# A change to a kernel

A Trainium2 kernel in raw Bass. Each change is traced through the code before it is run; then its result is given, and at the end why.

## The inputs

From the reference program:

~~~python
kernel_name = 'mk_seq_preln_d1_jaxref_r8_8eff33'
~~~

The reference program's inputs, by name, type and shape:

~~~text
L0_attn_x: float32 [8, 256, 128]
L0_attn_Wq: float32 [128, 128]
L0_attn_bq: float32 [128]
L0_attn_Wk: float32 [128, 128]
L0_attn_bk: float32 [128]
L0_attn_Wv: float32 [128, 128]
L0_attn_bv: float32 [128]
L0_attn_Wo: float32 [128, 128]
L0_attn_bo: float32 [128]
L0_ffn_w_router: float32 [128, 8]
L0_ffn_w1: float32 [8, 128, 512]
L0_ffn_b1: float32 [8, 512]
L0_ffn_w2: float32 [8, 512, 128]
L0_ffn_b2: float32 [8, 128]
~~~

## The kernel

This version passes the check below. Parts that the changes do not touch are left out, as marked.

~~~python
import concourse.bass as bass
from concourse import mybir
from contextlib import ExitStack
BATCHES, T, D = 8, 256, 128
HEADS, HD = 16, 8
TILES = T // 128
TOKENS = BATCHES * T
EXPERTS, HIDDEN, TOPK = 8, 512, 2
CAPACITY = int(1.5 * 4 * 256 * TOPK / EXPERTS)
SLOT_TILES = CAPACITY // 128
CHUNKS = HIDDEN // 128
SLOTS = EXPERTS * CAPACITY
ROW = D + 2
NOWHERE = 1 << 20
EPS = 1e-5
HALF = HEADS // 2
PART_ROWS = 96
SCORE_ROWS = PART_ROWS + 2
W_Q, W_K, W_QS, W_KS, W_V, W_O, W_R = 0, 128, 256, 384, 512, 640, 768
W_BIAS = W_R + EXPERTS
W_BV = W_BIAS + 4
W_COLS = W_BV + 1
C_ID, C_COS, C_SIN, C_UP, C_IOTA = 0, 128, 128 + T, 128 + 2 * T, 256 + 2 * T
C_TOK = C_IOTA + TILES * TOPK * EXPERTS
C_COLS = C_TOK + TILES
V_STEP = 265
V_BASE = [V_STEP * i - 9 * (i % 2) for i in range(4)]
V_COLS = 4 * V_STEP
FIRST, LAST = 1, 4
LOGITS, POS = 256, 320
XT_H = 1
SEAM = 8
DVE_LINKS, POOL_LINKS = 28, 6
class Count:
    def __init__(self, per_round):
        self.value, self.offset, self.per_round = 0, 0, per_round
    def in_loop(self):
        return not isinstance(self.offset, int)
    def next(self):
        self.value += 1
        return self.value + self.offset
def build(nc, x, wts, cst, bo, w1, b1, w2, b2, out, rows):
    fp32, fp32r, bf16 = mybir.dt.float32, mybir.dt.float32r, mybir.dt.bfloat16
    i32, u32 = mybir.dt.int32, mybir.dt.uint32
    ALU, ACT, AX = mybir.AluOpType, mybir.ActivationFunctionType, mybir.AxisListType
    ctx = ExitStack()
    with ctx:
        def sb(name, shape, dt=fp32):
            return ctx.enter_context(nc.sbuf_tensor(name, shape, dt))
        def sem(name):
            return ctx.enter_context(nc.semaphore(name))
        bank = [ctx.enter_context(nc.psum_tensor(f"bank{i}", [128, 512], fp32)) for i in range(8)]
        score_ps, max_ps, pv_ps = bank[0:2], bank[2:4], bank[4]
        psA, psB, psC = bank[5], bank[6], bank[7]
        W = sb("W", [128, W_COLS])
        C = sb("C", [128, C_COLS])
# ... lines 57 to 60 left out
        before = sb("before", [128, 128], bf16)
        every = sb("every", [128, 128], bf16)
        minus_half = sb("minus_half", [128, TILES])
        blank = sb("blank", [128, SLOTS // 256, ROW])
        ident = C[:, C_ID:C_ID + 128]
        def logits(t):
            return psC[:, LOGITS + EXPERTS * t:LOGITS + EXPERTS * t + EXPERTS]
# ... lines 68 to 77 left out
        QK = [sb(f"QK{p}", [SCORE_ROWS, HEADS, 2, T], fp32r) for p in range(2)]
        VA = sb("VA", [128, 2, V_COLS])
        negmax = sb("negmax", [128, 2, TILES, HALF])
        mparts = sb("mparts", [128, 2, TILES, 2, HALF], fp32r)
        mT = sb("mT", [2 * HALF, 2, T], fp32r)
        P = sb("P", [128, 8, 2 * T])
        O = sb("O", [128, 2, T])
        rsum = sb("rsum", [128, TILES * 8, 2])
        On = sb("On", [128, TILES, D])
        OT = sb("OT", [128, T])
        xres = sb("xres", [128, TILES, D])
        xbias = sb("xbias", [128, TILES, D])
        x1 = sb("x1", [128, TILES, D])
        stats2 = sb("stats2", [128, TILES, 6])
        mv2 = sb("mv2", [128, TILES, 2])
        rstd2 = sb("rstd2", [128, TILES])
        pay = sb("pay", [128, 2, TOPK, TILES, ROW])
        xn2T = sb("xn2T", [128, T])
        best = sb("best", [128, TILES, 8])
        besti = sb("besti", [128, TILES, 8], u32)
        choice = sb("choice", [128, TILES, TOPK])
        gap = sb("gap", [128, TILES])
        e2 = sb("e2", [128, TILES])
        den = sb("den", [128, TILES])
        onehot = sb("onehot", [128, TILES, TOPK, EXPERTS])
        chosen = sb("chosen", [128, TILES, EXPERTS], bf16)
        seen = sb("seen", [128, TILES + 1, EXPERTS], bf16)
        hit = sb("hit", [128, TILES, TOPK, EXPERTS])
        slot = sb("slot", [128, TILES, TOPK])
        over = sb("over", [128, TILES, TOPK])
        base = sb("base", [128, TILES, TOPK])
        dest = sb("dest", [128, 2, TILES, TOPK], i32)
        tok = sb("tok", [128, TILES])
        w1s = sb("w1s", [128, 2, HIDDEN])
# ... lines 112 to 125 left out
        stats1_ok, xn1_ok = sem("stats1_ok"), sem("xn1_ok")
        xT_ps, xT_ok, qk_ps, qs_ps, qk_ev, qs_ev = (sem(n) for n in ("xT_ps", "xT_ok", "qk_ps", "qs_ps", "qk_ev", "qs_ev"))
        v_ps, v_ok, rope_ok, hi_ok, parts_ok = (sem(n) for n in ("v_ps", "v_ok", "rope_ok", "hi_ok", "parts_ok"))
        moved = [sem("moved0"), sem("moved1")]
        max_ps_ok, max_ok, mparts_ok, mT_ps, mT_ok = (sem(n) for n in ("max_ps_ok", "max_ok", "mparts_ok", "mT_ps", "mT_ok"))
        max_in = [sem("max_in0"), sem("max_in1")]
        score_ok, prob_ok, pv_ok, O_ok = sem("score_ok"), sem("prob_ok"), sem("pv_ok"), sem("O_ok")
        Otr_ok, On_ok, OT_ps, OT_ok, y_ok = (sem(n) for n in ("Otr_ok", "On_ok", "OT_ps", "OT_ok", "y_ok"))
        xbias_ok, x1_ok, rstd1_ok, rstd2_ok, xn2_ok = (
            sem(n) for n in ("xbias_ok", "x1_ok", "rstd1_ok", "rstd2_ok", "xn2_ok"))
        tail_dma = sem("tail_dma")
        xn2T_ps, xn2T_ok, logit_ok, gap_ok, e2_ok, chosen_ok = (
            sem(n) for n in ("xn2T_ps", "xn2T_ok", "logit_ok", "gap_ok", "e2_ok", "chosen_ok"))
        pos_ok, slot_ok, pay_ok, rows2_ok = (sem(n) for n in ("pos_ok", "slot_ok", "pay_ok", "rows2_ok"))
        sent = [sem("sent0"), sem("sent1")]
        w_in, xe_in = [sem(f"w_in{n}") for n in range(2)], [sem(f"xe_in{n}") for n in range(4)]
        xeT_ps, xeT_ok, h_ps, hA_ok, hV_ok, ye_ps, yb_ok, yg_ok, added = (
            sem(n) for n in ("xeT_ps", "xeT_ok", "h_ps", "hA_ok", "hV_ok", "ye_ps", "yb_ok", "yg_ok", "added"))
        dve_chain, pool_chain = sem("dve_chain"), sem("pool_chain")
        dve_passed, pool_passed = sem("dve_passed"), sem("pool_passed")
        def steps(engine, late, early, count=None):
            rounds = (LAST - FIRST + 1) // 2
            for s in range(-4, FIRST):
                late(s, s)
                early(s + 1, s + 1)
            before_loop = count.value if count else 0
            with engine.Fori(0, rounds) as i:
                round_of[0] = i
                if count:
                    count.offset = i * count.per_round
                for j in range(2):
                    late(FIRST + 2 * i + j, FIRST + j)
                    early(FIRST + 2 * i + j + 1, FIRST + j + 1)
            round_of[0] = 0
            if count:
                assert count.value - before_loop == count.per_round, count.value - before_loop
                count.offset, count.value = 0, before_loop + rounds * count.per_round
            for s in range(LAST + 1, BATCHES + 1):
                late(s, s)
                early(s + 1, s + 1)
        def by_heads(heads):
            return (lambda s, k: heads(s, k, range(SEAM, HEADS))), (lambda s, k: heads(s, k, range(SEAM)))
        def live(like, b):
            return 0 <= like + b < BATCHES
        round_of = [0]
        def pair(s, k, b):
            return (k + b) // 2 + 1 + round_of[0]
        def atleast(engine, semaphore, value, like):
            assert like or isinstance(round_of[0], int)
            if like > 0:
                engine.wait_ge(semaphore, value)
        def apart(engine, passed):
            if not isinstance(round_of[0], int):
                engine.sem_inc(passed, 1)
        free_from_start = {"pe": (Otr_ok, OT_ps), "dve": (x1_ok, slot_ok), "pool": (xbias_ok, pay_ok)}
        block = ctx.enter_context(nc.Block())
        @block.sync
        def _(sp):
            def x_rows(b):
                return x[bass.ds(b * T, T), :].rearrange("(t p) d -> p t d", p=128)
            sp.dma_start(xin[:, 0], x_rows(0)).then_inc(x_in[0], 16)
# ... lines 187 to 192 left out
            def load_expert(e, j):
                sp.dma_start(w1s[:, j], w1[bass.ds(e * D, D), :]).then_inc(w_in[j], 16)
                sp.dma_start(w2s[:, j], w2[bass.ds(e * HIDDEN, HIDDEN), :].rearrange("(c p) d -> p c d", p=128)
                             ).then_inc(w_in[j], 16)
                sp.dma_start(b1s[:, j], b1[bass.ds(e * 128, 128), :]).then_inc(w_in[j], 16)
                sp.dma_start(b2s[:, j], b2[bass.ds(e, 1), :].rearrange("a d -> (a d)").partition_broadcast(128)
                             ).then_inc(w_in[j], 16)
            def moves(s, k):
                def move(half, b, kb):
                    p = kb % 2
                    if isinstance(b, int) and b < 2:
                        sp.wait_ge(zero_ok[p], half + 1)
                    atleast(sp, score_ok, (b - 2) * HEADS + (half + 1) * HALF, kb - 1)
                    sp.wait_ge(parts_ok, b + 1)
                    a, z = 64 * half, 64 * half + 64
                    for n, (lo, st) in enumerate([(0, 2), (0, 3), (1, 1)]):
                        sp.dma_start(QK[p][n * HD:(n + 1) * HD, half * HALF:(half + 1) * HALF].bitcast(fp32),
                                     parts[a:z, p, lo:lo + st + 1:st, :].bitcast(fp32)).then_inc(moved[half], 16)
                def move_max(half, b, kb):
                    p = kb % 2
                    sp.wait_ge(mT_ok, 2 * b + half + 1)
                    sp.dma_start(QK[p][PART_ROWS:SCORE_ROWS, half * HALF:(half + 1) * HALF, 0].bitcast(fp32),
                                 mT[:, half].bitcast(fp32)).then_inc(max_in[half], 16)
                return move, move_max
            def early(s, k):
                move, move_max = moves(s, k)
                if live(k, -1):
                    sp.wait_ge(xbias_ok, s)
                    sp.dma_start(xres[:], x_rows(s - 1)).then_inc(tail_dma, 16)
                if live(k, 1):
                    move(1, s + 1, k + 1)
                if live(k, 0):
                    move_max(1, s, k)
            def late(s, k):
                move, move_max = moves(s, k)
                if 1 <= k + 3 < BATCHES:
                    atleast(sp, xn1_ok, s + 2, k + 2)
                    sp.dma_start(xin[:, (k + 3) % 2], x_rows(s + 3)).then_inc(x_in[(k + 3) % 2], 16)
                if live(k, 2):
                    move(0, s + 2, k + 2)
                if live(k, 1):
                    move_max(0, s + 1, k + 1)
                if live(k, -1):
                    sp.wait_ge(x1_ok, s + 1)
                    sp.dma_start(out[bass.ds((s - 1) * T, T), :].rearrange("(t p) d -> p t d", p=128),
                                 x1[:]).then_inc(tail_dma, 16)
                if k == BATCHES - 2:
                    for e in range(2):
                        load_expert(e, e)
            steps(sp, late, early)
            for parity in range(2):
                sp.wait_ge(sent[parity], 16 + 16 * TILES * TOPK * BATCHES // 2)
            def load_rows(e, p):
                sp.dma_start(xe[:, p], rows[bass.ds(e * CAPACITY, CAPACITY), :].rearrange("(t p) r -> p t r", p=128)
                             ).then_inc(xe_in[p], 16)
            for e in range(4):
                load_rows(e, e)
            def refill(e):
                sp.wait_ge(ye_ps, e + 1)
                sp.wait_ge(yb_ok, e + 1)
                load_expert(e + 2, e % 2)
            for e in range(EXPERTS - 2):
                refill(e)
                if e < EXPERTS - 4:
                    sp.wait_ge(added, 16 * SLOT_TILES * (e + 1))
                    load_rows(e + 4, e)
            sp.wait_ge(added, 16 * SLOT_TILES * EXPERTS)
        @block.tensor
        def _(pe):
# ... lines 262 to 265 left out
            pe.wait_ge(bv_ok, 1)
            mm(psC[:, 0:D], bv_rep[:], W[:, W_O:W_O + D], start=True, stop=True).then_inc(bias_ps, 1)
            pe.wait_ge(cst_in, 16)
            def heads(s, k, run):
                p = k % 2
                def x_transpose():
                    pe.wait_ge(xn1_ok, s + 3)
                    atleast(pe, mT_ok, 2 * s + 1, k + 1)
                    for t in range(TILES):
                        i = tr(psB[:, 128 * t:128 * t + 128], xn1[:, p, t], ident)
                    i.then_inc(xT_ps, 1)
                def project(ps, cols, wait_bank, done):
                    pe.wait_ge(xT_ok, s + 3)
                    wait_bank()
                    for n, c in enumerate(cols):
                        i = mm(ps[:, T * n:T * n + T], W[:, c:c + 128], xT[:, p], start=True, stop=True)
                    i.then_inc(done, 1)
                def project_v():
                    if live(k, 2):
                        pe.wait_ge(qk_ev, s + 3)
                    for t in range(TILES):
                        i = mm(psB[:, 128 * t:128 * t + 128], xT[:, 1 - p, 128 * t:128 * t + 128],
                               W[:, W_V:W_V + 128], start=True, stop=True)
                    i.then_inc(v_ps, 1)
                def max_transpose(half, b, kb, ps):
                    pe.wait_ge(mparts_ok, 2 * b + half + 1)
                    for t in range(TILES):
                        i = tr(ps[0:2 * HALF, 128 * t:128 * t + 128],
                               mparts[:, half, t].rearrange("p a h -> p (a h)").bitcast(fp32), ident)
                    i.then_inc(mT_ps, 1)
                def max_scores(h):
                    g = (s + 1) * HEADS + h
                    if h % HALF == 0:
                        pe.wait_ge(moved[h // HALF], 48 * (s + 2))
                    atleast(pe, max_ok, g - 1, (k + 1) * HEADS + h - 1)
                    for t in range(TILES):
                        i = mm(max_ps[h % 2][:, T * t:T * t + T], QK[1 - p][0:PART_ROWS, h, 0, 128 * t:128 * t + 128],
                               QK[1 - p][0:PART_ROWS, h, 1, :], start=True, stop=True)
                    i.then_inc(max_ps_ok, 1)
                def scores(h):
                    g = s * HEADS + h
                    if h % HALF == 0:
                        pe.wait_ge(max_in[h // HALF], 16 * (s + 1))
                    atleast(pe, prob_ok, g - 1, k * HEADS + h - 1)
                    for t in range(TILES):
                        i = mm(score_ps[h % 2][:, T * t:T * t + T], QK[p][0:SCORE_ROWS, h, 1, 128 * t:128 * t + 128],
                               QK[p][0:SCORE_ROWS, h, 0, :], start=True, stop=True)
                    i.then_inc(score_ok, 1)
                def values(b, kb, n):
                    grp, pos = n // 2, n % 2
                    pe.wait_ge(prob_ok, b * HEADS + 4 * n + 4)
                    if n == 0:
                        pe.wait_ge(v_ok, b + 1)
# ... lines 319 to 327 left out
                def o_transpose():
                    pe.wait_ge(O_ok, s)
                    pe.wait_ge(slot_ok, s)
                    for t in range(TILES):
                        for g in range(2):
                            i = tr(psC[:, 256 * t + 128 * g:256 * t + 128 * g + 128],
                                   O[:, g, 128 * t:128 * t + 128], ident)
                    i.then_inc(Otr_ok, 1)
                def on_transpose():
                    pe.wait_ge(On_ok, s)
                    for t in range(TILES):
                        i = tr(psC[:, 128 * t:128 * t + 128], On[:, t], ident)
                    i.then_inc(OT_ps, 1)
                def project_out():
                    pe.wait_ge(OT_ok, s)
                    for t in range(TILES):
                        i = mm(psC[:, 128 * t:128 * t + 128], OT[:, 128 * t:128 * t + 128], W[:, W_O:W_O + D],
                               start=True, stop=True)
                    i.then_inc(y_ok, 1)
                def xn2_transpose():
                    pe.wait_ge(xn2_ok, s - 1)
                    for t in range(TILES):
                        i = tr(psC[:, 128 * t:128 * t + 128], pay[:, p, 0, t, 0:D], ident)
                    i.then_inc(xn2T_ps, 1)
                def router():
                    pe.wait_ge(xn2T_ok, s - 1)
                    for t in range(TILES):
                        i = mm(logits(t), xn2T[:, 128 * t:128 * t + 128], W[:, W_R:W_R + EXPERTS], start=True, stop=True)
                    i.then_inc(logit_ok, 1)
                def positions():
                    pe.wait_ge(chosen_ok, s - 1)
                    mm(psC[:, POS:POS + TILES * EXPERTS], before[:], chosen[:].rearrange("p t e -> p (t e)"),
                       start=True, stop=False)
                    mm(psC[:, POS:POS + TILES * EXPERTS], every[:], seen[:, 0:TILES].rearrange("p t e -> p (t e)"),
                       start=False, stop=True).then_inc(pos_ok, 1)
                for h in run:
                    if live(k, 0):
                        scores(h)
                    if live(k, 1):
                        max_scores(h)
                    if k == 0 and h == 0:
# ... lines 369 to 404 left out
            steps(pe, *by_heads(heads))
            pe.wait_ge(prob_ok, BATCHES * HEADS)
            pe.wait_ge(max_ok, BATCHES * HEADS)
            pe.wait_ge(mT_ok, 2 * BATCHES)
            pe.wait_ge(O_ok, BATCHES)
            def gather(e, r, q):
                pe.wait_ge(xe_in[q], 16 * (r + 1))
                pe.wait_ge(xeT_ok, e)
                for t in range(SLOT_TILES):
                    last = tr(bank[4][:, 128 * t:128 * t + 128], xe[:, q, t, 0:D], ident)
                last.then_inc(xeT_ps, 1)
            def expert(e, r, q, after):
                j = q % 2
                pe.wait_ge(w_in[j], 64 * (2 * r + q // 2 + 1))
                pe.wait_ge(xeT_ok, e + 1)
                for c in range(CHUNKS):
                    mm(bank[c][:, 0:CAPACITY], w1s[:, j, 128 * c:128 * c + 128], xeT[:, j], start=True, stop=True
                       ).then_inc(h_ps, 1)
                if after:
                    gather(e + 1, r + (q + 1) // 4, (q + 1) % 4)
                pe.wait_ge(yb_ok, e)
                for t in range(SLOT_TILES):
                    for c in range(CHUNKS):
                        if t == 0:
                            pe.wait_ge(hV_ok if c % 2 else hA_ok, 2 * e + c // 2 + 1)
                        last = mm(bank[5][:, 128 * t:128 * t + 128], hT[:, c, 128 * t:128 * t + 128],
                                  w2s[:, j, c], start=(c == 0), stop=(c == CHUNKS - 1))
                last.then_inc(ye_ps, 1)
            gather(0, 0, 0)
            for r in range(EXPERTS // 4):
                for q in range(4):
                    expert(4 * r + q, r, q, 4 * r + q < EXPERTS - 1)
        @block.scalar
        def _(act):
            fn = nc.scalar.activation
            act.wait_ge(wts_in, 16)
            act.wait_ge(va_set, 1)
            def heads(s, k, run):
                p = k % 2
                def probs(h):
                    g = s * HEADS + h
                    act.wait_ge(score_ok, g + 1)
                    if h % 4 == 0:
                        atleast(act, pv_ok, 4 * s + h // 4 - 1, 4 * k + h // 4 - 1)
                    fn(P[:, h % 8], score_ps[h % 2][:], ACT.Exp, scale=float(HD) ** -0.5).then_inc(prob_ok, 1)
                def copy_max(half, b, ps):
                    act.wait_ge(mT_ps, 2 * b + half + 1)
                    atleast(act, max_in[half], 16 * b, k + 1 - half)
                    fn(mT[:, half], ps[0:2 * HALF, 0:T], ACT.Copy).then_inc(mT_ok, 1)
                def copy_x():
                    act.wait_ge(xT_ps, s + 3)
                    atleast(act, v_ps, s + 1, k + 1)
                    fn(xT[:, p], psB[:, 0:T], ACT.Copy).then_inc(xT_ok, 1)
                def copy_v():
                    act.wait_ge(v_ps, s + 2)
                    atleast(act, pv_ok, 4 * s, k)
                    v = VA[:, 1 - p].rearrange("p (i r) -> p i r", r=V_STEP)[:, :, 0:256]
                    fn(v.rearrange("p i (g c) -> p i g c", c=32)[:, :, :, 0:HD],
                       psB[:, 0:2 * 128].rearrange("p (i g c) -> p i g c", i=4, c=HD), ACT.Copy).then_inc(v_ok, 1)
                def copy_o():
                    act.wait_ge(pv_ok, 4 * s)
                    act.wait_ge(Otr_ok, s)
                    fn(O[:].rearrange("p g t -> p (g t)"), pv_ps[:], ACT.Copy).then_inc(O_ok, 1)
                def copy_on():
                    act.wait_ge(OT_ps, s + 1)
                    fn(OT[:], psC[:, 0:T], ACT.Copy).then_inc(OT_ok, 1)
                def copy_xn2():
                    act.wait_ge(xn2T_ps, s - 1)
                    fn(xn2T[:], psC[:, 0:T], ACT.Copy).then_inc(xn2T_ok, 1)
                def second_rows():
                    act.wait_ge(xn2_ok, s - 1)
                    fn(pay[:, p, 1, :, 0:D], pay[:, p, 0, :, 0:D], ACT.Copy).then_inc(rows2_ok, 1)
                def exp_gap():
                    act.wait_ge(gap_ok, s - 1)
                    fn(e2[:], gap[:], ACT.Exp).then_inc(e2_ok, 1)
                for h in run:
                    if live(k, 0):
                        probs(h)
                    if h == 1 and live(k, -1):
                        copy_o()
                    if h == XT_H + 1 and live(k, 2):
                        copy_x()
                    if h == 2 and live(k, 0):
                        copy_max(1, s, psA)
                    if h == 1 and live(k, -2):
                        copy_xn2()
                    if h == 3 and live(k, -2):
                        second_rows()
                    if h == 5 and live(k, -2):
                        exp_gap()
                    if h == 10 and live(k, -1):
                        copy_on()
                    if h == 9 and live(k, 1):
                        copy_v()
                    if h == 12 and live(k, 1):
                        copy_max(0, s + 1, psB)
            steps(act, *by_heads(heads))
            def expert(e, j):
                act.wait_ge(xeT_ps, e + 1)
                fn(xeT[:, j], bank[4][:, 0:CAPACITY], ACT.Copy).then_inc(xeT_ok, 1)
                for c in (0, 2):
                    act.wait_ge(h_ps, 4 * e + c + 1)
                    act.wait_ge(ye_ps, e)
                    fn(hT[:, c], bank[c][:, 0:CAPACITY], ACT.Relu, bias=b1s[:, j, c:c + 1]).then_inc(hA_ok, 1)
            for e in range(EXPERTS):
                expert(e, e % 2)
        @block.vector
        def _(dve):
            V = nc.vector
            count = Count(DVE_LINKS)
            def link(ins, alone=False):
                ins.then_inc(dve_chain, 1)
                dve.wait_ge(dve_chain, count.next())
                if alone:
                    apart(dve, dve_passed)
            for free in free_from_start["dve"]:
                dve.sem_inc(free, 1)
            V.memset(ones[:], 1.0).then_inc(ones_set, 1)
            V.memset(QK[1][0:PART_ROWS, 0:HALF].bitcast(fp32), 0.0).then_inc(zero_ok[1], 1)
            link(V.memset(VA[:], 0.0))
            for p in range(2):
# ... lines 526 to 530 left out
            def first_constants():
                dve.wait_ge(wts_in, 16)
                V.tensor_copy(bv_rep[:], W[:, W_BV:W_BV + 1].to_broadcast([128, 128])).then_inc(bv_ok, 1)
                V.memset(every[:], 1.0)
                V.tensor_copy(before[:], C[:, C_UP:C_UP + 128]).then_inc(before_ok, 1)
            def second_constants():
                dve.wait_ge(bias_ps, 1)
                dve.wait_ge(bo_in, 16)
                V.tensor_tensor(attn_bias[:], psC[:, 0:D], bo_all[:], ALU.add).then_inc(attn_bias_ok, 1)
            def heads(s, k, run):
                p = k % 2
                def reduce(h):
                    g = (s + 1) * HEADS + h
                    dve.wait_ge(max_ps_ok, g + 1)
                    V.tensor_reduce(negmax[:, h // HALF, :, h % HALF],
                                    max_ps[h % 2][:].rearrange("p (t k) -> p t k", t=TILES),
                                    axis=AX.X, op=ALU.max, negate=True).then_inc(max_ok, 1)
                def split_max(half):
                    dve.wait_ge(max_ok, (s + 1) * HEADS + (half + 1) * HALF)
                    atleast(dve, mT_ps, 2 * (s + 1) + half - 1, k + 1)
                    link(V.tensor_copy(mparts[:, half, :, 0], negmax[:, half]))
                    V.tensor_tensor(mparts[:, half, :, 1], negmax[:, half], mparts[:, half, :, 0].bitcast(fp32),
                                    ALU.subtract).then_inc(mparts_ok, 1)
                def norm1_stats():
                    b = (k + 3) % 2
                    dve.wait_ge(x_in[b], 16 * pair(s, k, 3))
                    atleast(dve, xn1_ok, s + 2, k + 2)
                    for t in range(TILES):
                        i = V.bn_stats(stats1[:, b, t], xin[:, b, t])
                    link(i, True)
                    for t in range(TILES):
                        i = V.bn_aggr(mv1[:, b, t], stats1[:, b, t])
                    i.then_inc(stats1_ok, 1)
                def norm1():
                    b = (k + 3) % 2
                    dve.wait_ge(rstd1_ok, s + 4)
                    atleast(dve, xT_ps, s + 2, k + 2)
                    for t in range(TILES):
                        i = V.tensor_scalar(xn1[:, b, t], xin[:, b, t], mv1[:, b, t, 0:1], rstd1[:, b, t:t + 1],
                                            ALU.subtract, ALU.mult)
                    i.then_inc(xn1_ok, 1)
                def norm2():
                    dve.wait_ge(rstd2_ok, s)
                    for t in range(TILES):
                        i = V.tensor_scalar(pay[:, 1 - p, 0, t, 0:D], x1[:, t], mv2[:, t, 0:1], rstd2[:, t:t + 1],
                                            ALU.subtract, ALU.mult)
                    i.then_inc(xn2_ok, 1)
                def rotate(ps, ready, first, table, into, done):
                    dve.wait_ge(ready, s + 3)
                    atleast(dve, rope_ok, s + 2, k + 2)
                    for n in range(2):
                        i = V.scalar_tensor_tensor(
                            out=into[:, n], in0=ps[:, T * n:T * n + T],
                            scalar=W[:, W_BIAS + first + n:W_BIAS + first + n + 1], in1=C[:, table:table + T],
                            op0=ALU.add, op1=ALU.mult)
                    i.then_inc(done, 1)
                def normalise():
                    dve.wait_ge(Otr_ok, s + 1)
                    o = psC[:].rearrange("p (a c) -> p a c", c=32)[:, :, 0:18].rearrange("p a (b r) -> p a b r", r=9)
                    link(V.reciprocal(rsum[:].unsqueeze(3), o[:, :, :, HD:HD + 1]))
                    dve.wait_ge(OT_ps, s)
                    V.tensor_tensor(On[:].rearrange("p t (a b d) -> p (t a) b d", b=2, d=HD), o[:, :, :, 0:HD],
                                    rsum[:].unsqueeze(3).to_broadcast([128, TILES * 8, 2, HD]), ALU.mult
                                    ).then_inc(On_ok, 1)
                def residual():
                    dve.wait_ge(y_ok, s)
                    dve.wait_ge(xbias_ok, s + 1)
                    dve.wait_ge(tail_dma, 16 * (2 * s - 1))
                    dve.wait_ge(pay_ok, s)
                    link(V.tensor_tensor(x1[:], psC[:, 0:T].rearrange("p (t d) -> p t d", t=TILES), xbias[:], ALU.add))
                    for t in range(TILES):
                        i = V.bn_stats(stats2[:, t], x1[:, t])
                    link(i, True)
                    for t in range(TILES):
                        i = V.bn_aggr(mv2[:, t], stats2[:, t])
                    i.then_inc(x1_ok, 1)
                def choose():
                    dve.wait_ge(logit_ok, s - 1)
                    apart(dve, dve_passed)
                    for t in range(TILES):
                        i = V.max(best[:, t], logits(t))
                    link(i, True)
                    for t in range(TILES):
                        i = V.max_index(besti[:, t], best[:, t], logits(t))
                    V.tensor_tensor(gap[:], best[:, :, 1], best[:, :, 0], ALU.subtract).then_inc(gap_ok, 1)
                    dve.wait_ge(gap_ok, s - 1)
                    link(V.tensor_copy(choice[:], besti[:, :, 0:TOPK]))
                    link(V.tensor_tensor(
                        onehot[:], choice[:].unsqueeze(3).to_broadcast([128, TILES, TOPK, EXPERTS]),
                        C[:, C_IOTA:C_IOTA + TILES * TOPK * EXPERTS].rearrange("p (t k e) -> p t k e", t=TILES, k=TOPK),
                        ALU.is_equal))
                    link(V.tensor_tensor(chosen[:], onehot[:, :, 0], onehot[:, :, 1], ALU.add))
                    link(V.tensor_tensor(seen[:, 1], seen[:, 0], chosen[:, 0], ALU.add))
                    V.tensor_tensor(seen[:, 2], seen[:, 1], chosen[:, 1], ALU.add).then_inc(chosen_ok, 1)
                def place():
                    dve.wait_ge(pos_ok, s - 1)
                    dve.wait_ge(e2_ok, s - 1)
                    dve.wait_ge(pay_ok, s)
                    for t in range(TILES):
                        i = V.tensor_tensor(
                            hit[:, t], onehot[:, t],
                            psC[:, POS + EXPERTS * t:POS + EXPERTS * t + EXPERTS].unsqueeze(1).to_broadcast(
                                [128, TOPK, EXPERTS]), ALU.mult)
                    link(i)
                    V.tensor_reduce(slot[:], hit[:], axis=AX.X, op=ALU.add)
                    V.tensor_copy(seen[:, 0], seen[:, 2])
                    link(V.tensor_scalar(den[:], e2[:], 1.0, None, ALU.add))
                    V.tensor_scalar(over[:], slot[:], float(CAPACITY), float(NOWHERE), ALU.is_ge, ALU.mult)
                    V.scalar_tensor_tensor(out=base[:], in0=choice[:], scalar=float(CAPACITY), in1=slot[:],
                                           op0=ALU.mult, op1=ALU.add)
                    link(V.reciprocal(pay[:, p, 0, :, D:D + 1], den[:].unsqueeze(2)))
                    V.tensor_tensor(dest[:, p], base[:], over[:], ALU.add)
                    V.tensor_tensor(pay[:, p, 1, :, D], pay[:, p, 0, :, D], e2[:], ALU.mult).then_inc(slot_ok, 1)
                for h in run:
                    if live(k, 1):
                        reduce(h)
                        if h % HALF == HALF - 1:
                            split_max(h // HALF)
                    if h == 2 and live(k, -2):
                        choose()
                    if h == XT_H + 2 and live(k, 2):
                        rotate(psB, qk_ps, 0, C_COS, rot1, qk_ev)
                    if h == XT_H + 3 and live(k, 2):
                        rotate(psA, qs_ps, 2, C_SIN, rot2, qs_ev)
# ... lines 655 to 658 left out
                    if h == 9 and live(k, 3):
# ... lines 660 to 662 left out
                        if k == -2:
                            second_constants()
                            V.memset(QK[1][0:PART_ROWS, HALF:HEADS].bitcast(fp32), 0.0).then_inc(zero_ok[1], 1)
                    if h == 11 and live(k, 3):
                        norm1()
                    if h == 12 and live(k, -1):
                        residual()
                    if h == 14 and live(k, -1):
                        norm2()
            steps(dve, *by_heads(heads), count)
            def expert(e, j):
                for c in (1, 3):
                    dve.wait_ge(h_ps, 4 * e + c + 1)
                    dve.wait_ge(ye_ps, e)
                    V.tensor_scalar(hT[:, c], bank[c][:, 0:CAPACITY], b1s[:, j, c:c + 1], 0.0, ALU.add, ALU.max
                                    ).then_inc(hV_ok, 1)
                dve.wait_ge(ye_ps, e + 1)
                dve.wait_ge(yg_ok, e)
                V.tensor_tensor(yb[:], bank[5][:, 0:CAPACITY].rearrange("p (t d) -> p t d", d=D),
                                b2s[:, j].unsqueeze(1).to_broadcast([128, SLOT_TILES, D]), ALU.add
                                ).then_inc(yb_ok, 1)
# ... lines 684 to 686 left out
        def _(pool):
            G = nc.gpsimd
            count = Count(POOL_LINKS)
            def link(ins):
                ins.then_inc(pool_chain, 1)
                pool.wait_ge(pool_chain, count.next())
                apart(pool, pool_passed)
            for free in free_from_start["pool"]:
                pool.sem_inc(free, 1)
            G.memset(QK[0][0:PART_ROWS, 0:HALF].bitcast(fp32), 0.0).then_inc(zero_ok[0], 1)
            link(G.memset(minus_half[:], -0.5))
            def inverse_deviation(mv, rstd, done):
                link(G.tensor_scalar(rstd, mv[:, :, 1], 1.0, EPS, ALU.mult, ALU.add))
                G.tensor_tensor(rstd, rstd, minus_half[:], ALU.pow).then_inc(done, 1)
            def norm1(s, k):
                b = (k + 3) % 2
                pool.wait_ge(stats1_ok, s + 4)
                apart(pool, pool_passed)
                inverse_deviation(mv1[:, b], rstd1[:, b], rstd1_ok)
            def split_rope(s, k):
                p = k % 2
                pool.wait_ge(qk_ev, s + 3)
                pool.wait_ge(qs_ev, s + 3)
                G.tensor_tensor(rope[:], rot1[:], rot2[:], ALU.add).then_inc(rope_ok, 1)
                for half in range(2):
                    atleast(pool, moved[half], 48 * (s + 1), k + 1)
                pool.wait_ge(rope_ok, s + 3)
                apart(pool, pool_passed)
                G.tensor_scalar(parts[:, p, 0:4:2], rope[:], 1.0, 0.0, ALU.mult, ALU.add).then_inc(hi_ok, 1)
                pool.wait_ge(hi_ok, s + 3)
                G.tensor_tensor(parts[:, p, 1:4:2], rope[:], parts[:, p, 0:4:2].bitcast(fp32), ALU.subtract
                                ).then_inc(parts_ok, 1)
            def add_residual(s, k):
                pool.wait_ge(tail_dma, 16 * (2 * s - 1))
                pool.wait_ge(x1_ok, s)
                if k == 1:
                    pool.wait_ge(attn_bias_ok, 1)
                G.tensor_tensor(xbias[:], xres[:], attn_bias[:].unsqueeze(1).to_broadcast([128, TILES, D]), ALU.add
                                ).then_inc(xbias_ok, 1)
            def norm2(s, k):
                p = (k - 1) % 2
                pool.wait_ge(x1_ok, s + 1)
                pool.wait_ge(sent[p], 16 + 16 * TILES * TOPK * pair(s, k, -3))
                if k == 1:
                    pool.wait_ge(sent[1 - p], 16)
                apart(pool, pool_passed)
                inverse_deviation(mv2[:], rstd2[:], rstd2_ok)
                link(G.tensor_copy(pay[:, p, :, :, D + 1].bitcast(i32), tok[:].unsqueeze(1).to_broadcast(
                    [128, TOPK, TILES])))
                G.tensor_scalar(tok[:], tok[:], 1.0, float(T), ALU.mult, ALU.add).then_inc(pay_ok, 1)
            def dispatch(s, k, t):
                p = k % 2
                if t == 0:
                    pool.wait_ge(slot_ok, s)
                    pool.wait_ge(rows2_ok, s - 1)
                    apart(pool, pool_passed)
                for c in range(TOPK):
                    G.indirect_dma_start(
                        out=rows, out_offset=bass.IndirectOffsetOnAxis(ap=dest[:, p, t, c:c + 1], axis=0),
                        in_=pay[:, p, c, t], in_offset=None, bounds_check=SLOTS - 1, oob_is_err=False,
                    ).then_inc(sent[p], 16)
            def early(s, k):
                if live(k, -1):
                    add_residual(s, k)
                if live(k, 2):
                    split_rope(s, k)
                if live(k, -2):
                    dispatch(s, k, 0)
                    dispatch(s, k, 1)
            def late(s, k):
                if live(k, 3):
                    norm1(s, k)
                if live(k, -1):
                    norm2(s, k)
                if k == -3:
                    G.memset(QK[0][0:PART_ROWS, HALF:HEADS].bitcast(fp32), 0.0).then_inc(zero_ok[0], 1)
                    link(G.memset(blank[:], 0.0))
                    G.memset(blank[:, :, D + 1:D + 2].bitcast(i32), NOWHERE).then_inc(blank_set, 1)
                    pool.wait_ge(blank_set, 1)
                    for n in range(2):
                        G.dma_start(rows.rearrange("(n p r) d -> n p r d", n=2, p=128)[n],
                                    blank[:, 0:SLOTS // 256]).then_inc(sent[n], 16)
                    pool.wait_ge(cst_in, 16)
                    link(G.tensor_copy(tok[:], C[:, C_TOK:C_TOK + TILES]))
            steps(pool, late, early, count)
            pool.wait_ge(tail_dma, 16 * 2 * BATCHES)
            def expert(e, q):
                pool.wait_ge(yb_ok, e + 1)
                G.tensor_tensor(yg[:, q % 2], yb[:], xe[:, q, :, D:D + 1].to_broadcast([128, SLOT_TILES, D]), ALU.mult
                                ).then_inc(yg_ok, 1)
                pool.wait_ge(yg_ok, e + 1)
                atleast(pool, added, 16 * SLOT_TILES * e, e)
                for t in range(SLOT_TILES):
                    G.indirect_dma_start(
                        out=out, out_offset=bass.IndirectOffsetOnAxis(ap=xe[:, q, t, D + 1:D + 2].bitcast(i32), axis=0),
                        in_=yg[:, q % 2, t], in_offset=None, bounds_check=TOKENS - 1, oob_is_err=False,
                        compute_op=ALU.add).then_inc(added, 16)
            for e in range(EXPERTS):
                expert(e, e % 4)
def kernel(**inputs):
# ... lines 787 to 803 left out
    row_feature = np.tile(np.repeat(np.arange(HD), HALF), 2)
    part = np.arange(128)
    cst = np.concatenate([
        np.eye(128), cos.T[row_feature], sin.T[row_feature], part[:, None] < part[None, :],
        np.tile(np.arange(EXPERTS), (128, TILES * TOPK)), part[:, None] + 128 * np.arange(TILES)[None, :],
    ], axis=1).astype(np.float32)
# ... lines 810 to 817 left out
    args = {n: nc.dram_tensor(n, a.shape, mybir.dt.from_np(a.dtype), kind="ExternalInput").ap()
            for n, a in arrays.items()}
    out = nc.dram_tensor("out", (TOKENS, D), mybir.dt.float32, kind="ExternalOutput").ap()
    rows = nc.dram_tensor("rows", (SLOTS, ROW), mybir.dt.float32, kind="Internal").ap()
# ... lines 822 to 825 left out
~~~

## The check

Each version is built for the chip and then run in the instruction-level simulator with its race detector on. The run must end, and the outputs must be finite and agree with the reference within bounds. A version can fail by a data race, a semaphore race, a deadlock, NaN or inf, wrong values, a read of memory that it has not written, or a refusal by the build. The simulator fills memory that was never written with NaN and refuses most reads of bytes that still belong to an earlier tile. The race detector takes semaphore waits and drains, with what follows from them, as order. Queue order serves between TensorE's matmuls and transposes, except in the row-tile case below; on another engine it does not order a compute instruction's write after an earlier compute instruction's read, whatever the distance. It also counts as data races, when nothing orders them, two engines on one PSUM bank and 32-partition quadrant, reads included; two matmuls from different row tiles of one tiling mode into one bank and quadrant; and two Pool instructions in which different Q7 cores both read or both write the same 16 partitions, the cores being counted from each operand's start partition. A wait on an engine's compute instruction covers its earlier compute instructions. Most reads of SBUF or PSUM bytes last written under another tensor's name are refused, padding included.

## Change 1, to the kernel above

~~~diff
--- before.py
+++ after.py
@@ -30,7 +30,7 @@
 LOGITS, POS = 256, 320
 XT_H = 1
 SEAM = 8
-DVE_LINKS, POOL_LINKS = 28, 6
+DVE_LINKS, POOL_LINKS = 14, 10
 class Count:
     def __init__(self, per_round):
         self.value, self.offset, self.per_round = 0, 0, per_round
@@ -95,13 +95,12 @@
         xn2T = sb("xn2T", [128, T])
         best = sb("best", [128, TILES, 8])
         besti = sb("besti", [128, TILES, 8], u32)
-        choice = sb("choice", [128, TILES, TOPK])
         gap = sb("gap", [128, TILES])
         e2 = sb("e2", [128, TILES])
         den = sb("den", [128, TILES])
-        onehot = sb("onehot", [128, TILES, TOPK, EXPERTS])
-        chosen = sb("chosen", [128, TILES, EXPERTS], bf16)
-        seen = sb("seen", [128, TILES + 1, EXPERTS], bf16)
+        onehot = sb("onehot", [128, TILES, TOPK, EXPERTS], bf16)
+        chosen = sb("chosen", [128, EXPERTS])
+        seen = sb("seen", [128, EXPERTS], bf16)
         hit = sb("hit", [128, TILES, TOPK, EXPERTS])
         slot = sb("slot", [128, TILES, TOPK])
         over = sb("over", [128, TILES, TOPK])
@@ -131,8 +130,8 @@
         max_in = [sem("max_in0"), sem("max_in1")]
         score_ok, prob_ok, pv_ok, O_ok = sem("score_ok"), sem("prob_ok"), sem("pv_ok"), sem("O_ok")
         Otr_ok, On_ok, OT_ps, OT_ok, y_ok = (sem(n) for n in ("Otr_ok", "On_ok", "OT_ps", "OT_ok", "y_ok"))
-        xbias_ok, x1_ok, rstd1_ok, rstd2_ok, xn2_ok = (
-            sem(n) for n in ("xbias_ok", "x1_ok", "rstd1_ok", "rstd2_ok", "xn2_ok"))
+        xbias_ok, x1_ok, stats2_ok, rstd1_ok, rstd2_ok, xn2_ok = (
+            sem(n) for n in ("xbias_ok", "x1_ok", "stats2_ok", "rstd1_ok", "rstd2_ok", "xn2_ok"))
         tail_dma = sem("tail_dma")
         xn2T_ps, xn2T_ok, logit_ok, gap_ok, e2_ok, chosen_ok = (
             sem(n) for n in ("xn2T_ps", "xn2T_ok", "logit_ok", "gap_ok", "e2_ok", "chosen_ok"))
@@ -177,7 +176,7 @@
         def apart(engine, passed):
             if not isinstance(round_of[0], int):
                 engine.sem_inc(passed, 1)
-        free_from_start = {"pe": (Otr_ok, OT_ps), "dve": (x1_ok, slot_ok), "pool": (xbias_ok, pay_ok)}
+        free_from_start = {"pe": (Otr_ok, OT_ps), "act": (x1_ok,), "dve": (xn2_ok, slot_ok), "pool": (xbias_ok, pay_ok)}
         block = ctx.enter_context(nc.Block())
         @block.sync
         def _(sp):
@@ -340,12 +339,14 @@
                     i.then_inc(OT_ps, 1)
                 def project_out():
                     pe.wait_ge(OT_ok, s)
-                    for t in range(TILES):
-                        i = mm(psC[:, 128 * t:128 * t + 128], OT[:, 128 * t:128 * t + 128], W[:, W_O:W_O + D],
-                               start=True, stop=True)
+                    pe.wait_ge(xbias_ok, s + 1)
+                    for t in range(TILES):
+                        y = psC[:, 128 * t:128 * t + 128]
+                        mm(y, OT[:, 128 * t:128 * t + 128], W[:, W_O:W_O + D], start=True, stop=False)
+                        i = mm(y, ident, xbias[:, t], start=False, stop=True)
                     i.then_inc(y_ok, 1)
                 def xn2_transpose():
-                    pe.wait_ge(xn2_ok, s - 1)
+                    pe.wait_ge(xn2_ok, s)
                     for t in range(TILES):
                         i = tr(psC[:, 128 * t:128 * t + 128], pay[:, p, 0, t, 0:D], ident)
                     i.then_inc(xn2T_ps, 1)
@@ -356,10 +357,14 @@
                     i.then_inc(logit_ok, 1)
                 def positions():
                     pe.wait_ge(chosen_ok, s - 1)
-                    mm(psC[:, POS:POS + TILES * EXPERTS], before[:], chosen[:].rearrange("p t e -> p (t e)"),
-                       start=True, stop=False)
-                    mm(psC[:, POS:POS + TILES * EXPERTS], every[:], seen[:, 0:TILES].rearrange("p t e -> p (t e)"),
-                       start=False, stop=True).then_inc(pos_ok, 1)
+                    for t in range(TILES):
+                        at = psC[:, POS + EXPERTS * t:POS + EXPERTS * t + EXPERTS]
+                        i = mm(at, every[:], seen[:], start=True, stop=False)
+                        for c in range(TOPK):
+                            for u in range(t):
+                                mm(at, every[:], onehot[:, u, c], start=False, stop=False)
+                            i = mm(at, before[:], onehot[:, t, c], start=False, stop=(c == TOPK - 1))
+                    i.then_inc(pos_ok, 1)
                 for h in run:
                     if live(k, 0):
                         scores(h)
@@ -437,6 +442,8 @@
         @block.scalar
         def _(act):
             fn = nc.scalar.activation
+            for free in free_from_start["act"]:
+                act.sem_inc(free, 1)
             act.wait_ge(wts_in, 16)
             act.wait_ge(va_set, 1)
             def heads(s, k, run):
@@ -471,8 +478,13 @@
                 def copy_xn2():
                     act.wait_ge(xn2T_ps, s - 1)
                     fn(xn2T[:], psC[:, 0:T], ACT.Copy).then_inc(xn2T_ok, 1)
+                def copy_x1():
+                    act.wait_ge(y_ok, s)
+                    act.wait_ge(xn2_ok, s)
+                    act.wait_ge(tail_dma, 16 * (2 * s - 1))
+                    fn(x1[:].rearrange("p t d -> p (t d)"), psC[:, 0:T], ACT.Copy).then_inc(x1_ok, 1)
                 def second_rows():
-                    act.wait_ge(xn2_ok, s - 1)
+                    act.wait_ge(xn2_ok, s)
                     fn(pay[:, p, 1, :, 0:D], pay[:, p, 0, :, 0:D], ACT.Copy).then_inc(rows2_ok, 1)
                 def exp_gap():
                     act.wait_ge(gap_ok, s - 1)
@@ -498,6 +510,8 @@
                         copy_v()
                     if h == 12 and live(k, 1):
                         copy_max(0, s + 1, psB)
+                    if h == 12 and live(k, -1):
+                        copy_x1()
             steps(act, *by_heads(heads))
             def expert(e, j):
                 act.wait_ge(xeT_ps, e + 1)
@@ -542,15 +556,11 @@
                 def reduce(h):
                     g = (s + 1) * HEADS + h
                     dve.wait_ge(max_ps_ok, g + 1)
+                    if h % HALF == 0:
+                        atleast(dve, mparts_ok, 2 * (s + 1) + h // HALF - 1, k + 1)
                     V.tensor_reduce(negmax[:, h // HALF, :, h % HALF],
                                     max_ps[h % 2][:].rearrange("p (t k) -> p t k", t=TILES),
                                     axis=AX.X, op=ALU.max, negate=True).then_inc(max_ok, 1)
-                def split_max(half):
-                    dve.wait_ge(max_ok, (s + 1) * HEADS + (half + 1) * HALF)
-                    atleast(dve, mT_ps, 2 * (s + 1) + half - 1, k + 1)
-                    link(V.tensor_copy(mparts[:, half, :, 0], negmax[:, half]))
-                    V.tensor_tensor(mparts[:, half, :, 1], negmax[:, half], mparts[:, half, :, 0].bitcast(fp32),
-                                    ALU.subtract).then_inc(mparts_ok, 1)
                 def norm1_stats():
                     b = (k + 3) % 2
                     dve.wait_ge(x_in[b], 16 * pair(s, k, 3))
@@ -592,18 +602,15 @@
                     V.tensor_tensor(On[:].rearrange("p t (a b d) -> p (t a) b d", b=2, d=HD), o[:, :, :, 0:HD],
                                     rsum[:].unsqueeze(3).to_broadcast([128, TILES * 8, 2, HD]), ALU.mult
                                     ).then_inc(On_ok, 1)
-                def residual():
-                    dve.wait_ge(y_ok, s)
-                    dve.wait_ge(xbias_ok, s + 1)
-                    dve.wait_ge(tail_dma, 16 * (2 * s - 1))
+                def norm2_stats():
+                    dve.wait_ge(x1_ok, s + 1)
                     dve.wait_ge(pay_ok, s)
-                    link(V.tensor_tensor(x1[:], psC[:, 0:T].rearrange("p (t d) -> p t d", t=TILES), xbias[:], ALU.add))
                     for t in range(TILES):
                         i = V.bn_stats(stats2[:, t], x1[:, t])
                     link(i, True)
                     for t in range(TILES):
                         i = V.bn_aggr(mv2[:, t], stats2[:, t])
-                    i.then_inc(x1_ok, 1)
+                    i.then_inc(stats2_ok, 1)
                 def choose():
                     dve.wait_ge(logit_ok, s - 1)
                     apart(dve, dve_passed)
@@ -614,14 +621,10 @@
                         i = V.max_index(besti[:, t], best[:, t], logits(t))
                     V.tensor_tensor(gap[:], best[:, :, 1], best[:, :, 0], ALU.subtract).then_inc(gap_ok, 1)
                     dve.wait_ge(gap_ok, s - 1)
-                    link(V.tensor_copy(choice[:], besti[:, :, 0:TOPK]))
-                    link(V.tensor_tensor(
-                        onehot[:], choice[:].unsqueeze(3).to_broadcast([128, TILES, TOPK, EXPERTS]),
+                    V.tensor_tensor(
+                        onehot[:], besti[:, :, 0:TOPK].unsqueeze(3).to_broadcast([128, TILES, TOPK, EXPERTS]),
                         C[:, C_IOTA:C_IOTA + TILES * TOPK * EXPERTS].rearrange("p (t k e) -> p t k e", t=TILES, k=TOPK),
-                        ALU.is_equal))
-                    link(V.tensor_tensor(chosen[:], onehot[:, :, 0], onehot[:, :, 1], ALU.add))
-                    link(V.tensor_tensor(seen[:, 1], seen[:, 0], chosen[:, 0], ALU.add))
-                    V.tensor_tensor(seen[:, 2], seen[:, 1], chosen[:, 1], ALU.add).then_inc(chosen_ok, 1)
+                        ALU.is_equal).then_inc(chosen_ok, 1)
                 def place():
                     dve.wait_ge(pos_ok, s - 1)
                     dve.wait_ge(e2_ok, s - 1)
@@ -633,19 +636,18 @@
                                 [128, TOPK, EXPERTS]), ALU.mult)
                     link(i)
                     V.tensor_reduce(slot[:], hit[:], axis=AX.X, op=ALU.add)
-                    V.tensor_copy(seen[:, 0], seen[:, 2])
+                    V.tensor_reduce(chosen[:], onehot[:].rearrange("p t k e -> p e (t k)"), axis=AX.X, op=ALU.add)
                     link(V.tensor_scalar(den[:], e2[:], 1.0, None, ALU.add))
                     V.tensor_scalar(over[:], slot[:], float(CAPACITY), float(NOWHERE), ALU.is_ge, ALU.mult)
-                    V.scalar_tensor_tensor(out=base[:], in0=choice[:], scalar=float(CAPACITY), in1=slot[:],
+                    V.scalar_tensor_tensor(out=base[:], in0=besti[:, :, 0:TOPK], scalar=float(CAPACITY), in1=slot[:],
                                            op0=ALU.mult, op1=ALU.add)
                     link(V.reciprocal(pay[:, p, 0, :, D:D + 1], den[:].unsqueeze(2)))
                     V.tensor_tensor(dest[:, p], base[:], over[:], ALU.add)
+                    V.tensor_tensor(seen[:], seen[:], chosen[:], ALU.add)
                     V.tensor_tensor(pay[:, p, 1, :, D], pay[:, p, 0, :, D], e2[:], ALU.mult).then_inc(slot_ok, 1)
                 for h in run:
                     if live(k, 1):
                         reduce(h)
-                        if h % HALF == HALF - 1:
-                            split_max(h // HALF)
                     if h == 2 and live(k, -2):
                         choose()
                     if h == XT_H + 2 and live(k, 2):
@@ -666,7 +668,7 @@
                     if h == 11 and live(k, 3):
                         norm1()
                     if h == 12 and live(k, -1):
-                        residual()
+                        norm2_stats()
                     if h == 14 and live(k, -1):
                         norm2()
             steps(dve, *by_heads(heads), count)
@@ -718,14 +720,14 @@
                                 ).then_inc(parts_ok, 1)
             def add_residual(s, k):
                 pool.wait_ge(tail_dma, 16 * (2 * s - 1))
-                pool.wait_ge(x1_ok, s)
+                atleast(pool, y_ok, s - 1, k - 1)
                 if k == 1:
                     pool.wait_ge(attn_bias_ok, 1)
                 G.tensor_tensor(xbias[:], xres[:], attn_bias[:].unsqueeze(1).to_broadcast([128, TILES, D]), ALU.add
                                 ).then_inc(xbias_ok, 1)
             def norm2(s, k):
                 p = (k - 1) % 2
-                pool.wait_ge(x1_ok, s + 1)
+                pool.wait_ge(stats2_ok, s)
                 pool.wait_ge(sent[p], 16 + 16 * TILES * TOPK * pair(s, k, -3))
                 if k == 1:
                     pool.wait_ge(sent[1 - p], 16)
@@ -745,7 +747,16 @@
                         out=rows, out_offset=bass.IndirectOffsetOnAxis(ap=dest[:, p, t, c:c + 1], axis=0),
                         in_=pay[:, p, c, t], in_offset=None, bounds_check=SLOTS - 1, oob_is_err=False,
                     ).then_inc(sent[p], 16)
+            def split_max(s, k, half):
+                pool.wait_ge(max_ok, (s + 1) * HEADS + (half + 1) * HALF)
+                atleast(pool, mT_ps, 2 * (s + 1) + half - 1, k + 1)
+                apart(pool, pool_passed)
+                link(G.tensor_scalar(mparts[:, half, :, 0], negmax[:, half], 1.0, 0.0, ALU.mult, ALU.add))
+                G.tensor_tensor(mparts[:, half, :, 1], negmax[:, half], mparts[:, half, :, 0].bitcast(fp32),
+                                ALU.subtract).then_inc(mparts_ok, 1)
             def early(s, k):
+                if live(k, 0):
+                    split_max(s - 1, k - 1, 1)
                 if live(k, -1):
                     add_residual(s, k)
                 if live(k, 2):
@@ -754,6 +765,8 @@
                     dispatch(s, k, 0)
                     dispatch(s, k, 1)
             def late(s, k):
+                if live(k, 1):
+                    split_max(s, k, 0)
                 if live(k, 3):
                     norm1(s, k)
                 if live(k, -1):
~~~

### Trace

1. The diff, in order.
   - Links become 14 (DVE) and 10 (Pool).
   - `choice` goes; `onehot` is bf16, `chosen` fp32 [128, 8], `seen` bf16 [128, 8].
   - `stats2_ok` is new. `x1_ok` gets its free count from ACT, `xn2_ok` from DVE.
   - `project_out` adds `xbias` by an identity matmul and waits `xbias_ok`; the `xn2_ok` waits rise from s-1 to s.
   - `positions` is rebuilt per tile.
   - ACT gains `copy_x1` (psC to `x1`).
   - `reduce` waits `mparts_ok`; `split_max` moves to Pool.
   - `residual` becomes `norm2_stats`; `choose` and `place` drop copies.
   - Pool's `add_residual` waits `y_ok`, and its `norm2` waits `stats2_ok`.

2. Link counts. DVE per step: `norm1_stats` 1, `normalise` 1, `norm2_stats` 1, `choose` 1, `place` 3, so 7, and 14 per round of two. Pool: `norm1` 1, `norm2` 2, two `split_max` calls 2, so 5, and 10 per round. Both meet the assertion.

3. `x1_ok` and `xn2_ok`. ACT adds 1 and `copy_x1` in late(s) makes it s+1. SP and `norm2_stats` wait s+1, reached at 2 for s=1 and 9 for s=8. `xn2_ok` starts at 1 and DVE `norm2` in late(s) makes it s+1. In early(s), `xn2_transpose` needs late(s-1)'s norm, count s; the wait says s (2 at s=2, 9 at s=9). `second_rows` agrees.

4. Could `copy_x1` overwrite `x1` under a reader? It waits `xn2_ok` s, so DVE's reads for step s-1 are over. It waits `tail_dma` 16*(2s-1): at late(s), s loads and s-1 stores have been issued, exactly 2s-1, and store s needs `x1_ok` s+1. At s=4 that is 112, four loads and three stores.

5. Bank psC around `copy_x1`. It waits `y_ok` s, so both `project_out` tiles are written. The next PE write is `xn2_transpose` in early(s+1), waiting `xn2_ok` s+1, which follows `norm2`, `x1_ok` and the ACT read. `o_transpose` comes after that on PE and waits `slot_ok`, covering DVE's POS reads. No two engines meet in the bank.

6. Accumulation. In `project_out` tile 0's group ends before tile 1's `start=True`. The PSUM page of the Trainium skill says a start clears bits over the bank, not data, so finished columns survive. `mm(y, ident, xbias[:, t], ...)` computes ident.T @ xbias, fp32 with fp32. In `positions`, tile 0 sums `every`x`seen` and two `before`x`onehot`. Tile 1 adds `every`x`onehot[:, 0, c]`. These are the former counts, and the groups are likewise sequential.

7. `xbias` rewrite. Its only reader is now PE. Pool's `atleast(pool, y_ok, s - 1, k - 1)` orders the write after `project_out` of step s-1. At k=1 it is skipped, with a Python integer round; in the loop k is 2 and 3, so like is 1 and 2 and the assertion holds. PE's wait `xbias_ok` s+1 is met after Pool's early(s), since the free count is 1.

8. `split_max` on Pool. Late(s): `max_ok` (s+1)*16+8 is met by the early(s) reduces. Early(s), called with s-1: (s+1)*16 is met by h=15 of late(s-1). `mT_ps` 2(s+1)+half-1 is the previous batch's transpose of that half, so `mparts` is free. The subtract reads a half written before `link`. Operands are SBUF, start at partition 0, and have `[128, TILES, HALF]` shape; no PSUM is touched.

9. `negmax` rewrite. `reduce` at h=0 waits `mparts_ok` 2s+1, batch s half 0 complete; at h=8 it waits 2s+2, half 1 complete. For batch 0, k=-1 skips it. The increment sits on the subtract, and a wait covers the earlier Pool instruction, so both reads are over.

10. Does that close a loop of waits? Pool in late(s) does `split_max` 0, `norm1`, `norm2`, then early(s+1) starts with `split_max` 1. `norm2` waits `stats2_ok` s, from DVE h=12 of late(s), which needs ACT h=12 and PE `project_out`. Those need `xbias` from Pool's early(s), already passed. ACT's `copy_max(0, ...)` at h=12 needs `mparts` half 0, the first item of Pool's late(s). Pool's early(s) before it needs `slot_ok`, `rows2_ok`, `qk_ev` and moved halves, none from late(s) provided `place` runs before h=8; that line is left out but unchanged. `project_out`'s position in PE `heads` is also left out; scores(h) needs probs only to h-2, so ACT stopping after probs(12) lets PE reach h=14. DVE's late h=8 wait needs Pool's early first item, behind only late(s-1) work. No cycle appears.

11. `stats2`, `mv2`, `rstd2`. `norm2_stats` waits `pay_ok` s, covering Pool's read of `mv2`. The old link after the add is gone: can `bn_stats` overwrite `stats2` under the previous `bn_aggr`? DVE `norm2` waited `rstd2_ok`, which Pool raises after `stats2_ok`, so that aggregate is over. `rstd2` is rewritten after `stats2_ok` s, which covers the earlier DVE `norm2`.

12. Router buffers on DVE.
   - `onehot` is read by PE until `pos_ok`, then by `hit` and `chosen`, both before `link(den)`; the next write is in the next `choose`.
   - `besti` is written before `gap_ok` is waited; `base` reads it before the reciprocal's link, and the next `max_index` follows another link.
   - `chosen` is written before `link(den)` and read after; its next write is after links.
   - `seen` is written after `pos_ok`; the next `positions` waits `chosen_ok`, a later DVE increment covering it.
   - `hit` reads one PSUM input only. The `(t k)` merge is stride 8, count 4.
   - The VectorE page of the skill says integer operands are converted to fp32, so u32 indices below 8 compare and multiply exactly. `chosen` is fp32, and the reduction does not accumulate narrowly, since VectorE computes in fp32; `seen` stays at most 16 per partition, exact in bf16.

13. The initial clearing of `seen` is in the left-out lines of the `for p in range(2)` neighbourhood, so its extent under the new shape is not seen. No printed line shows it short.

14. Removed blocks: the dropped DVE links might have ordered other reuse. `rsum` has links in `norm2_stats` and `choose`, `best` has `gap_ok`, `mv1` has `xn1_ok`; each still stands.

15. Weighing. Every count, order and operand traced closes. The riskiest new access is ACT's write of `x1` from psC, closed by `act.wait_ge(xn2_ok, s)` with the `tail_dma` and `y_ok` waits. The residual doubt is the unseen clearing of `seen`. The forecast is a pass.

Verdict before the run: it passes the check (chance of passing: 80 in 100).

### Result

The version passed the check.

## Why change 1 passed

A near version failed with a data race:

~~~text
PsumBankConflict: PSUM bank conflict (core 0): Activation READ(bank7) and the earlier DVE READ(bank7) both use PSUM bank 7, partitions 0-31, and nothing orders them: the earlier instruction is DVE instruction #112 and engine Activation is only synchronized with DVE instructions through #101.
Prior Instruction I-2630 : DVE BNStats out=[dt.float32@stats2_set+6:[[12, 128], [1, 6]]] in=[dt.float32@bank7_set+128:[[512, 128], [1, 128]]]  update:S[dve_chain]++1
[cut]
~~~

From that version to this one:

~~~diff
--- before.py
+++ after.py
@@ -582,5 +582,4 @@
                 def norm2():
                     dve.wait_ge(rstd2_ok, s)
-                    dve.wait_ge(x1_ok, s + 1)
                     for t in range(TILES):
                         i = V.tensor_scalar(pay[:, 1 - p, 0, t, 0:D], x1[:, t], mv2[:, t, 0:1], rstd2[:, t:t + 1],
@@ -605,8 +604,8 @@
                                     ).then_inc(On_ok, 1)
                 def norm2_stats():
-                    dve.wait_ge(y_ok, s)
+                    dve.wait_ge(x1_ok, s + 1)
                     dve.wait_ge(pay_ok, s)
                     for t in range(TILES):
-                        i = V.bn_stats(stats2[:, t], psC[:, D * t:D * t + D])
+                        i = V.bn_stats(stats2[:, t], x1[:, t])
                     link(i, True)
                     for t in range(TILES):
~~~

The tightest place is psC, which is `bank[7]`, after `project_out`. ACT's `copy_x1` reads `psC[:, 0:T]` once `y_ok` is met, and DVE needs the same sums for its statistics. Here `norm2_stats` stays off the bank: it waits `dve.wait_ge(x1_ok, s + 1)` and runs `V.bn_stats(stats2[:, t], x1[:, t])` on SBUF. DVE's earlier reads in `normalise` precede `On_ok`, and through `OT_ps`, `OT_ok` and `y_ok` they precede the copy.

The near version waited `y_ok` and read `psC[:, D * t:D * t + D]`. ACT's waits are `y_ok`, `xn2_ok` s and `tail_dma`. None follows this step's `bn_stats`, since `xn2_ok` s comes from the previous step's normalisation. The message shows exactly that: a DVE BNStats reading bank7 at column 128 (t = 1) and an Activation read of bank 7, partitions 0-31, with Activation synchronized only through DVE #101 while the reader is #112. The Activation instruction is likely `copy_x1`; the message does not name it.

The deciding rule is the check's: two engines on one bank and quadrant, reads included. The PSUM page agrees, giving ScalarE-read with VectorE-read as a measured collision on trn2.

The trace in hindsight. The forecast was right. Step 5 decided it, helped by step 3. Step 5 concluded "No two engines meet in the bank" from the PE writes and the POS reads, without saying that `norm2_stats` now reads `x1` instead of psC; step 3 supplied its `x1_ok` s+1 wait. The recounts hold: 7 and 5 links per step give 14 and 10, and 16*7 is 112. Steps 5 and 10 leaned on left-out lines for the place of PE's calls and of `place`. Step 13's doubt about the clearing of `seen` is settled in the simulator by the pass.

To carry over. When a PSUM evacuation moves to another engine, list every remaining reader of that bank: two reads by ScalarE and VectorE in one quadrant need an order, or one must take the SBUF copy behind its completion semaphore.
